# A change to a kernel

A Trainium2 kernel in raw Bass. Each change is traced through the code before it is run; then its result is given, and at the end why.

## The inputs

From the reference program:

~~~python
kernel_name = 'mk_macaron_d2_jaxref_r8_1c71b8'
~~~

The reference program's inputs, by name, type and shape:

~~~text
L0_attn_x: float32 [4, 512, 128]
L0_attn_wq: float32 [128, 128]
L0_attn_bq: float32 [128]
L0_attn_wk: float32 [128, 128]
L0_attn_bk: float32 [128]
L0_attn_wv: float32 [128, 128]
L0_attn_bv: float32 [128]
L0_attn_wo: float32 [128, 128]
L0_attn_bo: float32 [128]
L0_attn_rot_cos: float32 [512, 4]
L0_attn_rot_sin: float32 [512, 4]
L0_ffn_k0: bool [256, 512]
L0_ffn_k1: bool [512, 512]
L0_ffn_k2: bool [512, 128]
L0_ffn_s0: float32 []
L0_ffn_s1: float32 []
L0_ffn_s2: float32 []
L1_attn_W_write: float32 [128, 128]
L1_attn_W_read: float32 [128, 128]
L1_attn_W_beta: float32 [8, 128]
L1_attn_decay: float32 [8]
L1_ffn_Wqkv: float32 [6, 128, 3072]
L1_ffn_q_scale: float32 [6, 64]
L1_ffn_k_scale: float32 [6, 64]
L1_ffn_Wo: float32 [6, 1024, 128]
L1_ffn_ln_g: float32 [6, 128]
L1_ffn_ln_b: float32 [6, 128]
L1_ffn_W1: float32 [6, 128, 682]
L1_ffn_b1: float32 [6, 682]
L1_ffn_W2: float32 [6, 341, 128]
L1_ffn_b2: float32 [6, 128]
~~~

## The kernel

This version passes the check below. Parts that the changes do not touch are left out, as marked.

~~~python
from contextlib import ExitStack
import numpy as np
import concourse.bass as bass
from concourse import mybir
P = 128
F32 = mybir.dt.float32
BF16 = mybir.dt.bfloat16
U8 = mybir.dt.uint8
I32 = mybir.dt.int32
ALU = mybir.AluOpType
ACT = mybir.ActivationFunctionType
AXX = mybir.AxisListType.X
BATCH, SEQ, DIM = 4, 512, 128
TOKENS = BATCH * SEQ
TILES = SEQ // P
PER = BATCH * TILES
EPS = 1e-5
DEPTH, HEADS, DH, WIN = 6, 16, 64, 32
INNER = HEADS * DH
PAIRS = HEADS // 2
HALF = DH // 2
WINS = P // WIN
KEYS = 2 * WIN
HALO = WIN
FF = int(DIM * 4 * 2 / 3)
FFB = -(-FF // P)
# ... lines 27 to 31 left out
TOTAL = DEPTH * PER
# ... lines 33 to 36 left out
NORMS = 2 * HEADS + TILES
class Tile:
    def __init__(self, run, i, k):
# ... lines 40 to 42 left out
        self.parity = k // PER % 2
        self.layer = i * 2 + (run * DEPTH + k // PER)
        self.batch = i * (2 * BATCH) + (run * DEPTH * BATCH + k // TILES)
        self.col = EDGE + SPAN * self.g + self.t * P
class Rows:
    def __init__(self, run, i, m):
        self.m = i * (2 * BATCH) + (run * DEPTH * BATCH + m)
        self.g, self.parity = m % BATCH, m // BATCH % 2
        self.col = EDGE + SPAN * self.g
class Step:
    def __init__(self, run, i, k):
        self.k, self.run, self.i = k, run, i
# ... lines 55 to 61 stand in the diff
        m, odd = divmod(self.k - at, TILES)
        return Rows(self.run, self.i, m) if odd == 0 and 0 <= m < DEPTH * BATCH else None
    def chain_at(self, k):
        if k < TOTAL:
            at = k
        elif k in (TOTAL, TOTAL + 4):
            at = TOTAL + (k - TOTAL) // 4
        else:
            return None
        return self.i * PERIOD + (self.run * (TOTAL + 2) + at) if at >= 0 else None
    def merge(self):
        if self.k < 2:
            return self.run * DEPTH, 0, (2 * self.k, 2 * self.k + 1)
        if self.k % PER in (5, 9) and self.k // PER + 1 < DEPTH:
            first = 0 if self.k % PER == 5 else 2
            return self.i * 2 + (self.run * DEPTH + self.k // PER + 1), (self.k // PER + 1) % 2, (first, first + 1)
        return None
    def bias(self):
        if self.k == 2:
            return self.run * DEPTH, 0
        if self.k % PER == 13 and self.k // PER + 1 < DEPTH:
            return self.i * 2 + (self.run * DEPTH + self.k // PER + 1), (self.k // PER + 1) % 2
        return None
# ... lines 85 to 101 left out
def windowed_layers(nc, run, sem, Z, consts, dram):
    tag = f"w{run}"
    ident, ident_b, mask = consts["ident"], consts["ident_b"], consts["mask"]
    centre, mean_col = consts["centre"], consts["mean_col"]
    N0, M0, L0 = run * TOTAL, run * DEPTH * BATCH, run * DEPTH
    ctx = ExitStack()
    with ctx:
        def sb(name, shape, dt=F32):
            return ctx.enter_context(nc.sbuf_tensor(f"{tag}_{name}", shape, dt))
        def ps(name, shape):
            return ctx.enter_context(nc.psum_tensor(f"{tag}_{name}", shape, F32))
# ... lines 113 to 115 left out
        w_vo = sb("w_vo", [P, 2, 2, PAIRS, DIM])
# ... lines 117 to 119 left out
        b_h = sb("b_h", [P, 2, 2 * FFB])
# ... lines 121 to 124 left out
        turned = sb("turned", [P, 2, 2, INNER])
        sumsq = sb("sumsq", [P, NORMS])
        bits = sb("bits", [P, NORMS], I32)
        newton = sb("newton", [P, NORMS])
        halved = sb("halved", [P, NORMS])
        c_1_5 = sb("c_1_5", [P, NORMS])
        inv_norm = sb("inv_norm", [P, NORMS])
        rstd = sb("rstd", [P, TILES])
# ... lines 133 to 145 stand in the diff
        w_in = [sem("w_in_even"), sem("w_in_odd")]
# ... lines 147 to 174 stand in the diff
            def load_qk(l):
                sp.dma_start(w_qk[:, l % 2, :], dram["w_qk"][l]).then_inc(w_in[l % 2], 16)
            def load_vo(l):
                sp.dma_start(flat(w_vT[:]), dram["w_vT"][l]).then_inc(wvo_in, 16)
                sp.dma_start(flat(w_o[:]), dram["w_o"][l]).then_inc(wvo_in, 16)
            def load_feed_forward(l):
                sp.dma_start(flat(w_1[:, l % 2]), dram["w_1"][l]).then_inc(w2_in[l % 2], 16)
                sp.dma_start(flat(w_2[:, l % 2]), dram["w_2"][l]).then_inc(w2_in[l % 2], 16)
# ... lines 183 to 190 left out
            sp.wait_ge(pe_m, 4 * L0 + 4)
            load_vo(1)
            for l in range(2, DEPTH):
                sp.wait_ge(pe_m, 4 * (L0 + l))
                load_vo(l)
                sp.wait_ge(pe_k, N0 + PER * (l - 1))
# ... lines 197 to 200 left out
        def _(pe):
            def project(T, which, done):
                for c in range(2):
                    cols = slice(which * INNER + c * 512, which * INNER + (c + 1) * 512)
                    last = nc.tensor.matmul(ps_qk[:, c, :], Z[:, T.col:T.col + P], w_qk[:, T.parity, cols],
                                            start=True, stop=True)
                last.then_inc(done, 1)
            def turn(B, which, done):
                for p in range(PAIRS):
# ... lines 210 to 219 stand in the diff
                                     spread(mask[:, min(B.t, 1), :], 1, [P, HEADS // 2, KEYS]),
                                     start=True, stop=False, skip_group_check=True)
                for p in range(PAIRS):
                    for w in range(WINS):
                        col = B.t * P + w * WIN
                        for h in range(2):
                            rows = slice(DH * h, DH * h + DH)
                            last = nc.tensor.matmul(
                                ps_heads[w * WIN:(w + 1) * WIN, h * PAIRS + p, :],
# ... lines 229 to 254 stand in the diff
                if quarter:
                    pe.wait_ge(act_m, layer * 4 + quarter)
                if quarter == 0:
                    pe.wait_ge(wvo_in, layer * 32 + 32)
                rows = slice(DH * (quarter % 2), DH * (quarter % 2) + DH)
                for j in range(4):
                    p = quarter // 2 * 4 + j
# ... lines 262 to 271 stand in the diff
                    for i in range(FFB):
                        last = nc.tensor.matmul(ps_f[:], w_2[:, s.down.parity, i, :], hid[:, i, :], start=i == 0,
                                                stop=i == FFB - 1)
                    last.then_inc(pe_down, 1)
# ... lines 276 to 288 stand in the diff
                if s.merge():
                    layer, parity, quarters = s.merge()
                    merge(layer, parity, quarters[0])
                if s.bias():
                    layer, parity = s.bias()
                    pe.wait_ge(w2_in[parity], (layer - parity) * 24 + 48)
                    for i in range(2 * FFB):
                        last = nc.tensor.matmul(ps_f[:, i:i + 1], w_1[:, parity, i, :], vec[:, parity, 1:2],
                                                start=True, stop=True, skip_group_check=True)
                    last.then_inc(pe_bias, 1)
                if s.cen:
                    if s.down:
                        pe.wait_ge(dve_z, s.down.m + 1)
                    elif s.C:
                        pe.wait_ge(act_xt, s.C.n + 1)
                    pe.wait_ge(dve_y, s.cen.m + 1)
                    nc.tensor.matmul(ps_f[:], centre[:], Z[:, s.cen.col:s.cen.col + SEQ], start=True,
                                     stop=True).then_inc(pe_cen, 1)
                if s.gate:
                    pe.wait_ge(dve_xn, s.gate.m + 1)
                    gate(s.gate, 0)
                if s.up:
                    pe.wait_ge(act_gate, s.up.m * FFB + FFB)
                    up(s.up, 0)
            def place_2(s):
# ... lines 314 to 360 stand in the diff
                nc.tensor.matmul(ps_f[:], w_1[:, f.parity, FFB + i, :], xn[:], start=True, stop=True).then_inc(pe_gate, 1)
            def up(f, i):
                if i:
                    pe.wait_ge(dve_hid, f.m * FFB + i)
                nc.tensor.matmul(ps_f[:], w_1[:, f.parity, i, :], xn[:], start=True, stop=True).then_inc(pe_up, 1)
            def step(s):
                T, A, B, C, D = s.T, s.A, s.B, s.C, s.D
                if T:
                    if T.k % PER == 0:
                        pe.wait_ge(w_in[T.parity], (T.layer - T.parity) * 8 + 16)
                    if T.t == 0 and T.k >= PER:
                        pe.wait_ge(dve_z, T.batch - BATCH + 1)
# ... lines 373 to 386 stand in the diff
                    pe.wait_ge(act_px, D.n * 2 + 2)
                    if D.k % PER == 0:
                        pe.wait_ge(act_m, D.layer * 4 + 4)
                    if D.t == 0:
                        pe.wait_ge(dve_y, D.batch)
                    output(D, range(PAIRS // 2))
                if B:
                    pe.wait_ge(pool_qk, B.n * 2 + 2)
                    pe.wait_ge(act_tq, B.n + 1)
# ... lines 396 to 424 stand in the diff
        def _(act):
            def square(T, which, done):
                act.wait_ge(done, T.n + 1)
# ... lines 428 to 444 stand in the diff
                    act.wait_ge(pe_down, f.m)
                nc.scalar.activation(hid[:, i, :], ps_f[:], ACT.Identity,
                                     bias=b_h[:, f.parity, FFB + i:FFB + i + 1]).then_inc(act_gate, 1)
            def step(s):
# ... lines 449 to 463 stand in the diff
                    turned_k = ps_t[:, :, :].rearrange("p a (b q) -> p (a b) q", q=P)
                    nc.scalar.activation(kT[:, :, HALO + B.t * P:HALO + (B.t + 1) * P], turned_k,
                                         ACT.Copy).then_inc(act_tk, 1)
                if s.up:
# ... lines 468 to 475 stand in the diff
                if s.cen:
                    f = s.cen
                    act.wait_ge(pe_cen, f.m + 1)
                    nc.scalar.activation(xn_sq[:], ps_f[:], ACT.Square)
# ... lines 480 to 503 stand in the diff
            walk(act, run, step)
        @block.vector
        def _(dve):
            lower, upper = slice(0, 64), slice(64, P)
            nc.vector.memset(Z[:, 0:EDGE], 0.0)
            nc.vector.memset(Z[:, EDGE + BATCH * SPAN:], 0.0)
            ends = Z[:, EDGE:EDGE + BATCH * SPAN].rearrange("p (b t) -> p b t", b=BATCH)
            nc.vector.memset(ends[lower, :, SEQ:SPAN], 0.0)
# ... lines 512 to 514 left out
            def rotate(T, which):
                dve.wait_ge(act_sq, T.n * 2 + which + 1)
                if T.k:
                    dve.wait_ge(pool_add, T.n * 2 + (which - 1))
                cos = spread(rot_l[:, T.parity, which, 0, T.t, :], 1, [P, HEADS, DH])
                nc.vector.tensor_tensor(turned[:, which, 0, :].rearrange("p (h d) -> p h d", d=DH),
                                        flat(ps_qk[:]).rearrange("p (h d) -> p h d", d=DH), cos, ALU.mult)
                swapped = flat(ps_qk[:]).rearrange("p (h two d) -> p h two d", two=2, d=HALF)[:, :, ::-1, :]
                sin = spread(rot_l[:, T.parity, which, 1, T.t, :].rearrange("p (two d) -> p two d", two=2),
                             1, [P, HEADS, 2, HALF])
                nc.vector.tensor_tensor(turned[:, which, 1, :].rearrange("p (h two d) -> p h two d", two=2, d=HALF),
                                        swapped, sin, ALU.mult).then_inc(dve_turn, 1)
            def sum_squares(T, which):
                nc.vector.reduce_sum(sumsq[:, which * HEADS:(which + 1) * HEADS], squares[:, which, :]
                                     .rearrange("p (h d) -> p h d", d=DH), AXX).then_inc(dve_ss, 1)
            def hidden(f, i):
                dve.wait_ge(pe_up, f.m * FFB + i + 1)
                if i == 0:
                    dve.wait_ge(act_gelu, f.m + 1)
                nc.vector.scalar_tensor_tensor(hid[:, i, :], ps_f[:], b_h[:, f.parity, i:i + 1], hid[:, i, :],
# ... lines 535 to 544 stand in the diff
                    dve.wait_ge(dve_sum, C.n + 1)
# ... lines 546 to 551 stand in the diff
                    f = s.down
                    dve.wait_ge(pe_down, f.m + 1)
                    for half, at in ((lower, f.col), (upper, f.col + 1)):
                        rows = Z[half, at:at + SEQ]
                        last = nc.vector.scalar_tensor_tensor(rows, ps_f[half, :], vec[half, f.parity, VEC - 1:VEC], rows,
                                                              ALU.add, ALU.add)
                    last.then_inc(dve_z, 1)
                if s.y:
                    f = s.y
                    dve.wait_ge(pe_y, D.n + 1)
                    for half, at in ((lower, f.col), (upper, f.col + 1)):
                        rows = Z[half, at:at + SEQ]
                        last = nc.vector.tensor_tensor(rows, ps_y[half, :], rows, ALU.add)
# ... lines 565 to 579 stand in the diff
                if s.up:
                    hidden(s.up, 2)
                if s.bc:
                    f = s.bc
                    dve.wait_ge(pe_bc, f.m + 1)
                    nc.vector.scalar_tensor_tensor(xn[:], xn[:], vec[:, f.parity, 0:1], ps_f[:],
                                                   ALU.mult, ALU.mult).then_inc(dve_xn, 1)
                if s.cen:
                    f = s.cen
                    dve.wait_ge(pe_var, f.m + 1)
                    nc.vector.tensor_scalar(sumsq[:, 2 * HEADS:NORMS], ps_f[:, 0:TILES], EPS, None,
# ... lines 591 to 597 stand in the diff
                                            by_half(spread(neg_max[:], 2, [P, HEADS, KEYS])),
                                            ALU.add).then_inc(dve_sub, 1)
                if T:
                    sum_squares(T, 1)
                if s.chain is not None:
                    if T:
                        dve.wait_ge(dve_ss, T.n * 2 + 2)
                    if s.cen:
                        dve.wait_ge(dve_var, s.cen.m + 1)
# ... lines 607 to 614 left out
                    nc.vector.tensor_scalar(bits[:], bits[:], -1.0, float(ROOT_BITS),
                                            ALU.mult, ALU.add).then_inc(dve_guess, 1)
# ... lines 617 to 619 left out
        def _(pool):
            def fold_scale(layer, parity):
# ... lines 622 to 630 left out
                last.then_inc(pool_rot, 1)
            def add(T, B, which, turned_out):
                pool.wait_ge(dve_turn, T.n * 2 + which + 1)
                if B:
                    pool.wait_ge(turned_out, B.n + 1)
                nc.gpsimd.tensor_tensor(qk[:, T.odd, which, :], turned[:, which, 0, :], turned[:, which, 1, :],
                                        ALU.add).then_inc(pool_add, 1)
            def invert_roots(chain, bc):
                pool.wait_ge(dve_guess, chain + 1)
                y = bits[:].bitcast(F32)
                for k in range(NEWTONS):
# ... lines 642 to 648 left out
                    nc.gpsimd.tensor_tensor(newton[:], newton[:], c_1_5[:], ALU.add).then_inc(pool_newton, 1)
                    pool.wait_ge(pool_newton, at + 3)
                    if bc and k == NEWTONS - 1:
                        rows = slice(2 * HEADS, NORMS)
                        nc.gpsimd.tensor_tensor(rstd[:], newton[:, rows], y[:, rows], ALU.mult).then_inc(pool_rstd, 1)
                        pool.wait_ge(pool_rstd, bc.m + 1)
                    nc.gpsimd.tensor_tensor(inv_norm[:], newton[:], y, ALU.mult).then_inc(
                        pool_newton if k < NEWTONS - 1 else pool_inv, 1)
                    y = inv_norm[:]
                pool.wait_ge(pool_inv, chain + 1)
            def normalise(A, which):
                pool.wait_ge(pool_add, A.n * 2 + which + 1)
                heads = qk[:, A.odd, which, :].rearrange("p (h d) -> p h d", d=DH)
                inv = inv_norm[:, which * HEADS:(which + 1) * HEADS]
                nc.gpsimd.tensor_tensor(heads, heads, spread(inv, 2, [P, HEADS, DH]), ALU.mult).then_inc(pool_qk, 1)
            def step(s):
# ... lines 665 to 676 stand in the diff
                if T:
                    add(T, B, 1, pe_tk)
                if s.k % PER == 6 and s.k // PER + 1 < DEPTH:
                    fold_scale(s.i * 2 + (s.k // PER + 1), (s.k // PER + 1) % 2)
            pool.wait_ge(tab_in, 32 * run + 32)
            fold_scale(0, 0)
            nc.gpsimd.memset(c_1_5[:], 1.5)
# ... lines 684 to 686 left out
def rotary_tables():
    half = np.arange(0, DH, 2, dtype=np.float32)
# ... lines 689 to 693 left out
    both = lambda a, b: np.concatenate([a, b], -1)
    cos, sin = np.cos(freqs), np.sin(freqs)
    rows = []
    for s in (8.0 * scale, 1.0 / scale):
        rows.append([both(cos * s, cos * s), both(-sin * s, sin * s)])
    rows = np.array(rows).astype(np.float32)
    rows = rows.reshape(2, 2, TILES, P, DH).transpose(3, 0, 1, 2, 4)
# ... lines 701 to 707 left out
def layer_weights(i, depth=DEPTH):
    A = lambda n: np.asarray(i[f"L1_ffn_{n}"])[:depth]
# ... lines 710 to 721 left out
    out.update(w_1=w1, w_2=w2.reshape(depth, FFB, P, DIM).transpose(0, 2, 1, 3), vec=np.concatenate(cols, -1))
# ... lines 723 to 726 left out
GROUPS = DIM // D0
# ... lines 728 to 733 left out
def layer_norm(nc, run, sem, src, dst, consts, shifted=False):
# ... lines 735 to 737 left out
    with ExitStack() as ctx:
# ... lines 739 to 741 left out
        ps = ctx.enter_context(nc.psum_tensor(f"{tag}_ps", [P, 5, SEQ], F32))
        cen = ctx.enter_context(nc.sbuf_tensor(f"{tag}_cen", [P, TOKENS], F32)) if shifted else dst
        mean_s, cen_s, sq_s, var_s, std_s, inv_s, sel_s, rep_s, out_s = [
            sem(n) for n in ("mean", "cen", "sq", "var", "std", "inv", "sel", "rep", "out")]
# ... lines 746 to 761 left out
        def _(act):
            for b in range(BATCH):
                act.wait_ge(cen_s, base + b + 1)
                nc.scalar.activation(sq[:, b, :], cen[:, cols[b]], ACT.Square).then_inc(sq_s, 1)
            act.wait_ge(var_s, run + 1)
            nc.scalar.activation(std[:], ps[:, BATCH, :], ACT.Sqrt, bias=eps[:, 0:1]).then_inc(std_s, 1)
# ... lines 768 to 774 left out
        def _(dve):
            for b in range(BATCH):
                dve.wait_ge(mean_s, base + b + 1)
                nc.vector.tensor_tensor(cen[:, cols[b]], src[:, cols[b]], ps[:, b, :], ALU.subtract).then_inc(cen_s, 1)
# ... lines 779 to 789 left out
def sign_ffn(nc, run, sem, XT, xn, dram):
    tag = f"f{run}"
    with ExitStack() as ctx:
        def sb(name, shape, dt=F32):
            return ctx.enter_context(nc.sbuf_tensor(f"{tag}_{name}", shape, dt))
# ... lines 795 to 798 left out
        ps = ctx.enter_context(nc.psum_tensor(f"{tag}_ps", [P, 8, SEQ], F32))
        loaded, diff, ready = sem("loaded"), sem("diff"), sem("ready")
        pe_0, pe_1, pe_2, act_0, act_1, dve_x = [sem(n) for n in ("pe_0", "pe_1", "pe_2", "act_0", "act_1", "dve_x")]
# ... lines 802 to 845 left out
        def _(dve):
            dve.wait_ge(loaded, 64 * run + 64)
            nc.vector.tensor_tensor(w0[:], k0[:, 0, :], k0[:, 1, :], ALU.subtract).then_inc(diff, 1)
            nc.vector.tensor_scalar(w1[:], k1[:], 2.0, -1.0, ALU.mult, ALU.add).then_inc(ready, 1)
            nc.vector.tensor_scalar(w2[:], k2[:], 2.0, -1.0, ALU.mult, ALU.add).then_inc(ready, 1)
# ... lines 851 to 855 left out
            for c in range(BATCH):
# ... lines 857 to 859 left out
                nc.vector.scalar_tensor_tensor(cols, ps[:, 6 + c % 2, :], s_use[:, 2:3], cols,
                                               ALU.mult, ALU.add).then_inc(dve_x, 1)
# ... lines 862 to 869 left out
    last = (J0 - 1) * QPAIRS
# ... lines 871 to 878 left out
def mixed_attention(nc, tag, XT, xn, consts, dram):
    ident, one = consts["ident"], consts["one"]
    with ExitStack() as ctx:
        def sb(name, shape, dt=F32):
            return ctx.enter_context(nc.sbuf_tensor(f"{tag}_{name}", shape, dt))
        def sem(name):
            return ctx.enter_context(nc.semaphore(f"{tag}_{name}"))
# ... lines 886 to 899 left out
        pT = sb("pT", [P, 4, 2, SEQ])
# ... lines 901 to 904 left out
        ps = ctx.enter_context(nc.psum_tensor(f"{tag}_ps", [P, 8, SEQ], F32))
        loaded, cleared = sem("loaded"), sem("cleared")
        products, rotated, scaled = sem("products"), sem("rotated"), sem("scaled")
        pe_b, dve_b, pe_p, act_p, pe_v, dve_v = [sem(n) for n in ("pe_b", "dve_b", "pe_p", "act_p", "pe_v", "dve_v")]
        pe_ring, dve_ring, pe_st, act_e = [sem(n) for n in ("pe_ring", "dve_ring", "pe_st", "act_e")]
        pe_o, act_o, dve_r = [sem(n) for n in ("pe_o", "act_o", "dve_r")]
# ... lines 911 to 927 left out
        def _(pe):
# ... lines 929 to 931 left out
            for which in range(2):
                for g in range(GROUPS):
                    for r in range(QUADS):
                        col = which * GROUPS + g
# ... lines 936 to 949 left out
            for bh in range(BATCH * H0):
                for q in range(QUADS):
                    last = nc.tensor.matmul(
                        ps[32 * q:32 * q + 32, 0:V_BANKS, :].rearrange("p a (h d) -> p (a h) d", d=KB * D0)[:, bh, :],
                        xn[:, bh * TOK:(bh + 1) * TOK], w_v[:, :, q, :], start=True, stop=True,
                        skip_group_check=True)
# ... lines 956 to 1020 left out
        def _(act):
            act.wait_ge(dve_b, 1)
            for n in range(2 * GROUPS):
                act.wait_ge(pe_p, n + 1)
                which, g = n // GROUPS, n % GROUPS
                nc.scalar.activation((QT, KT)[which][:, :, g, :], ps[:, n % 4, :].rearrange("p (a t) -> p a t", t=TOK),
                                     ACT.Identity, bias=b_r[:, which, g:g + 1]).then_inc(act_p, 1)
# ... lines 1028 to 1116 left out
def mixed_weights(i):
    A = lambda n: np.asarray(i[f"L0_attn_{n}"])
    rows = lambda v: np.broadcast_to(v.reshape(1, -1), (P, v.size))
# ... lines 1120 to 1126 left out
def sign_weights(i):
    A = lambda n: np.asarray(i[f"L0_ffn_{n}"])
# ... lines 1129 to 1132 left out
CH, HD = 64, 8
DD = DIM // HD
HQ, HALVES = 4, 2
SUB = 32
# ... lines 1137 to 1149 left out
    at = USES.index(name)
# ... lines 1151 to 1173 left out
def delta_weights(i):
    A = lambda n: np.asarray(i[f"L1_attn_{n}"])
# ... lines 1176 to 1187 left out
def delta_memory(nc, tag, XT, xn, consts, weights):
    ident = consts["ident"]
    d_w, d_tab, fetched = weights
    with ExitStack() as ctx:
        def sb(name, shape, dt=F32):
            return ctx.enter_context(nc.sbuf_tensor(f"{tag}_{name}", shape, dt))
        def sem(name):
            return ctx.enter_context(nc.semaphore(f"{tag}_{name}"))
        tab, at = {}, 0
# ... lines 1197 to 1206 left out
        at = HD * CH + 2 * CH
# ... lines 1208 to 1223 left out
        T = sb("T", [P, HQ, 2, TILES, SUB])
# ... lines 1225 to 1230 left out
        S = sb("S", [P, 2, 2, HQ, SUB])
        kv = sb("kv", [P, 2, HQ * DD])
        oT = sb("oT", [P, 2, SEQ])
        ps = ctx.enter_context(nc.psum_tensor(f"{tag}_ps", [P, 8, 512], F32))
        mk = lambda names: [sem(n) for n in names.split()]
        cleared, pe_x, act_sq, dve_sum, act_root, dve_norm, dve_rk = mk("cleared pe_x act_sq dve_sum act_root dve_norm dve_rk")
# ... lines 1237 to 1240 left out
        act_x1, dve_x1, dve_y2, act_x2, dve_x2, act_xt = mk("act_x1 dve_x1 dve_y2 act_x2 dve_x2 act_xt")
        pe_s1, act_u, act_oi, pe_s2, dve_kv, dve_s, dve_o, pe_y, dve_y = mk("pe_s1 act_u act_oi pe_s2 dve_kv dve_s dve_o pe_y dve_y")
        block = ctx.enter_context(nc.Block())
        def bank(b, name, r):
            return ps[:, 2 * (ring_use(b, name) % 2) + r, :]
        def pair(b, name):
# ... lines 1247 to 1249 left out
        def _(pe):
# ... lines 1251 to 1304 left out
            def gram_blocks(b, t, q, hr):
                for a in range(4):
                    at, col = t * P + a * SUB, (q * TILES + t) * SUB
# ... lines 1308 to 1310 left out
                for a in range(4):
                    at, col = t * P + a * SUB, 256 + (q * TILES + t) * SUB
# ... lines 1313 to 1409 left out
            def state_step(b, n):
                t, rows = n // 2, slice(CH * (n % 2), CH * (n % 2) + CH)
# ... lines 1412 to 1426 left out
            def value_step(b, n):
                t, rows = n // 2, slice(CH * (n % 2), CH * (n % 2) + CH)
# ... lines 1429 to 1464 left out
            def levels(b):
                at = 0
                for l in range(NL):
# ... lines 1468 to 1472 left out
                    for g in range(2):
                        for q in range(2):
                            for t in range(TILES):
                                for r in range(2):
                                    for a in range(4):
                                        hr, s, col = 2 * g + r, a % 2, ((g * 2 + q) * TILES + t) * SUB
                                        last = nc.tensor.matmul(bank(b, f"W{l}", r)[group(shift(l, r, a)), col:col + SUB],
                                                                M_T[group(a), l % 2, hr, q, t, s * SUB:(s + 1) * SUB],
                                                                T[group(a), hr, q, t, :], start=True, stop=True,
                                                                skip_group_check=True)
# ... lines 1483 to 1495 left out
                    if l < NL - 1:
                        for g in range(2):
                            for q in range(2):
                                for t in range(TILES):
                                    for r in range(2):
                                        for a in range(4):
                                            hr, y, col = 2 * g + r, group(shift(l, r, a)), ((g * 2 + q) * TILES + t) * SUB
# ... lines 1503 to 1509 left out
                    for g in range(2):
                        for q in range(2):
                            for t in range(TILES):
                                for r in range(2):
                                    for a in range(4):
                                        hr, y, col = 2 * g + r, group(shift(l, r, a)), ((g * 2 + q) * TILES + t) * SUB
# ... lines 1516 to 1535 left out
        def _(act):
# ... lines 1537 to 1556 left out
            def take_values(b, n):
                rows = slice(CH * (n % 2), CH * (n % 2) + CH)
# ... lines 1559 to 1848 left out
def build(nc, dram, out):
    with ExitStack() as ctx:
        def sb(name, shape, dt=F32):
            return ctx.enter_context(nc.sbuf_tensor(name, shape, dt))
        XT, ZT = sb("XT", [P, TOKENS]), sb("ZT", [P, TOKENS + 2 * P])
        ident, ident_b, mean_w = sb("ident", [P, P]), sb("ident_b", [P, P], BF16), sb("mean_w", [P, P])
# ... lines 1855 to 1857 left out
        loaded, ready, stored, added, fetched = [
            ctx.enter_context(nc.semaphore(n)) for n in ("loaded", "ready", "stored", "added", "fetched")]
# ... lines 1860 to 1914 left out
~~~

## The check

Each version is built for the chip and then run in the instruction-level simulator with its race detector on. The run must end, and the outputs must be finite and agree with the reference within bounds. A version can fail by a data race, a semaphore race, a deadlock, NaN or inf, wrong values, a read of memory that it has not written, or a refusal by the build. The simulator fills memory that was never written with NaN and refuses most reads of bytes that still belong to an earlier tile. The race detector takes semaphore waits and drains, with what follows from them, as order. Queue order serves between TensorE's matmuls and transposes, except in the row-tile case below; on another engine it does not order a compute instruction's write after an earlier compute instruction's read, whatever the distance. It also counts as data races, when nothing orders them, two engines on one PSUM bank and 32-partition quadrant, reads included; two matmuls from different row tiles of one tiling mode into one bank and quadrant; and two Pool instructions in which different Q7 cores both read or both write the same 16 partitions, the cores being counted from each operand's start partition. A wait on an engine's compute instruction covers its earlier compute instructions. Most reads of SBUF or PSUM bytes last written under another tensor's name are refused, padding included.

## Change 1, to the kernel above

~~~diff
--- before.py
+++ after.py
@@ -55,7 +55,6 @@
         self.T, self.A, self.B, self.C, self.D = [self.tile(age) for age in range(5)]
         self.chain, self.chain_before = self.chain_at(k), self.chain_at(k - 1)
         self.y, self.cen, self.bc, self.gate, self.up, self.down = [self.rows(at) for at in range(7, 13)]
-        self.edge = self.B if self.B and self.B.t == 0 else None
     def tile(self, age):
         return Tile(self.run, self.i, self.k - age) if 0 <= self.k - age < TOTAL else None
     def rows(self, at):
@@ -133,13 +132,13 @@
         qk = sb("qk", [P, 2, 2, INNER])
         qT = sb("qT", [P, PAIRS, P])
         kT = sb("kT", [P, PAIRS, HALO + SEQ])
-        x_win = sb("x_win", [P, TILES * WINS + 2, DIM])
+        x_tok = sb("x_tok", [P, TILES, 2, DIM])
         probs = sb("probs", [P, HEADS, KEYS])
         neg_max = sb("neg_max", [P, HEADS])
         row_sum = sb("row_sum", [P, HEADS])
         row_inv = sb("row_inv", [P, HEADS])
-        pT = sb("pT", [P, PAIRS, P])
-        px = sb("px", [P, 2, 2, 2, PAIRS, WIN])
+        pT = sb("pT", [P, 2, HEADS, WIN])
+        px = sb("px", [P, WINS, HEADS, WIN])
         xn = sb("xn", [P, SEQ])
         xn_sq = sb("xn_sq", [P, SEQ])
         hid = sb("hid", [P, FFB, SEQ])
@@ -147,28 +146,26 @@
         wvo_in, tab_in, edged, cleared = sem("wvo_in"), sem("tab_in"), sem("edged"), sem("cleared")
         w2_in = [sem("w2_in_even"), sem("w2_in_odd")]
         pe_q, pe_k, pe_tq, pe_tk, pe_s = sem("pe_q"), sem("pe_k"), sem("pe_tq"), sem("pe_tk"), sem("pe_s")
-        pe_xt, pe_xe, pe_pt, pe_px, pe_y, pe_m = sem("pe_xt"), sem("pe_xe"), sem("pe_pt"), sem("pe_px"), sem("pe_y"), sem("pe_m")
+        pe_xt, pe_px, pe_y, pe_m = sem("pe_xt"), sem("pe_px"), sem("pe_y"), sem("pe_m")
         pe_cen, pe_var, pe_bc, pe_gate = sem("pe_cen"), sem("pe_var"), sem("pe_bc"), sem("pe_gate")
         pe_up, pe_down, pe_bias = sem("pe_up"), sem("pe_down"), sem("pe_bias")
-        act_sq, act_tq, act_tk, act_xt, act_pt = sem("act_sq"), sem("act_tq"), sem("act_tk"), sem("act_xt"), sem("act_pt")
-        act_px, act_exp, act_m, act_xe = sem("act_px"), sem("act_exp"), sem("act_m"), sem("act_xe")
+        act_sq, act_tq, act_tk, act_xt = sem("act_sq"), sem("act_tq"), sem("act_tk"), sem("act_xt")
+        act_px, act_exp, act_m = sem("act_px"), sem("act_exp"), sem("act_m")
         act_cen, act_gate, act_gelu = sem("act_cen"), sem("act_gate"), sem("act_gelu")
         dve_turn, dve_ss, dve_floor, dve_shift, dve_guess = [
             sem(s) for s in ("dve_turn", "dve_ss", "dve_floor", "dve_shift", "dve_guess")]
-        dve_max, dve_sub, dve_sum, dve_inv = sem("dve_max"), sem("dve_sub"), sem("dve_sum"), sem("dve_inv")
+        dve_max, dve_sub, dve_sum, dve_inv, dve_pt = sem("dve_max"), sem("dve_sub"), sem("dve_sum"), sem("dve_inv"), sem("dve_pt")
         dve_y, dve_var, dve_xn, dve_hid, dve_z, dve_bias = [
             sem(s) for s in ("dve_y", "dve_var", "dve_xn", "dve_hid", "dve_z", "dve_bias")]
         pool_rot, pool_add, pool_newton, pool_inv, pool_qk, pool_p, pool_rstd = [
             sem(s) for s in ("pool_rot", "pool_add", "pool_newton", "pool_inv", "pool_qk", "pool_p", "pool_rstd")]
         ps_qk = ps("ps_qk", [P, 2, 512])
-        ps_t = ps("ps_t", [P, 2, 512])
-        ps_s = ps("ps_s", [P, 2, 512])
+        ps_w = ps("ps_w", [P, 4, 512])
+        ps_t, ps_s = ps_w[:, 0:2, :], ps_w[:, 2:4, :]
         ps_y = ps("ps_y", [P, 512])
         ps_f = ps("ps_f", [P, 512])
         ps_heads = ps_s[:, :, :].rearrange("p a (h k) -> p (a h) k", k=KEYS)
         flat = lambda ap: ap.rearrange("p a b -> p (a b)")
-        def slot(C, w, h):
-            return TILES * WINS + w if h and w < 2 and C.t == 0 else WINS * C.t + w - 2 * h
         block = ctx.enter_context(nc.Block())
         @block.sync
         def _(sp):
@@ -210,10 +207,11 @@
                     last = nc.tensor.transpose(ps_t[:, p // 4, (p % 4) * P:(p % 4 + 1) * P],
                                                qk[:, B.odd, which, p * P:(p + 1) * P], ident[:])
                 last.then_inc(done, 1)
-            def windows(B, at, count, done):
-                for w in range(count):
-                    last = nc.tensor.transpose(ps_f[:, w * P:(w + 1) * P], Z[:, at + w * WIN:at + w * WIN + P], ident[:])
-                last.then_inc(done, 1)
+            def tokens(B):
+                for half in range(2):
+                    at = B.col - WIN * (1 - half)
+                    last = nc.tensor.transpose(ps_f[:, half * P:(half + 1) * P], Z[:, at:at + P], ident[:])
+                last.then_inc(pe_xt, 1)
             def scores(B):
                 for a in range(2):
                     nc.tensor.matmul(ps_s[:, a, :], ident_b[:],
@@ -229,26 +227,20 @@
                                 qT[rows, p, w * WIN:(w + 1) * WIN], kT[rows, p, col:col + KEYS],
                                 start=False, stop=True, skip_group_check=True)
                 last.then_inc(pe_s, 1)
-            def turn_probs(C):
-                for p in range(PAIRS):
-                    last = nc.tensor.transpose(ps_t[:, p // 4, (p % 4) * P:(p % 4 + 1) * P],
-                                               probs[:, 2 * p:2 * p + 2, :].rearrange("p h k -> p (h k)"), ident[:])
-                last.then_inc(pe_pt, 1)
-            def gather(C, half, bank):
-                for v in range(2):
-                    w = 2 * half + v
-                    for h in range(2):
-                        rows = slice(h * KEYS, (h + 1) * KEYS)
-                        last = nc.tensor.matmul(
-                            bank[:, h, v * 256:(v + 1) * 256].rearrange("p (a q) -> p a q", q=WIN),
-                            x_win[rows, slot(C, w, h), :], pT[rows, :, w * WIN:(w + 1) * WIN], start=True, stop=True)
+            def gather(C):
+                for half in range(2):
+                    for w in range(WINS):
+                        rows = slice(w * WIN, (w + 1) * WIN)
+                        last = nc.tensor.matmul(ps_w[:, w, :], x_tok[rows, C.t, half, :],
+                                                pT[rows, half].rearrange("p h q -> p (h q)"),
+                                                start=half == 0, stop=half == 1)
                 last.then_inc(pe_px, 1)
             def output(D, pairs):
                 for p in pairs:
                     for h in range(2):
                         last = nc.tensor.matmul(
-                            ps_y[:, D.t * P:(D.t + 1) * P].rearrange("p (a v q) -> p a v q", a=2, q=WIN),
-                            w_vo[:, D.parity, h, p, :], px[:, :, h, :, p, :],
+                            ps_y[:, D.t * P:(D.t + 1) * P].rearrange("p (w q) -> p w q", q=WIN),
+                            w_vo[:, D.parity, h, p, :], px[:, :, 2 * p + h, :],
                             start=p == 0 and h == 0, stop=p == PAIRS - 1 and h == 1, skip_group_check=True)
                 return last
             def merge(layer, parity, quarter):
@@ -262,10 +254,6 @@
                     last = nc.tensor.matmul(ps_f[:, j * P:(j + 1) * P], w_vT[rows, p, :], w_o[rows, p, :],
                                             start=True, stop=True, skip_group_check=True)
                 last.then_inc(pe_m, 1)
-            def tokens(s):
-                if s.C:
-                    pe.wait_ge(act_xt, s.B.n)
-                windows(s.B, s.B.col - WIN, WINS, pe_xt)
             def place_0(s):
                 if s.down:
                     pe.wait_ge(dve_hid, s.down.m * FFB + FFB)
@@ -276,13 +264,15 @@
                 elif s.B and s.k % TILES:
                     if s.gate:
                         pe.wait_ge(dve_xn, s.gate.m + 1)
+                    elif s.bc:
+                        pe.wait_ge(dve_var, s.bc.m + 1)
                     elif s.k == 6:
                         pe.wait_ge(act_m, L0 * 4 + 6)
-                    if s.k % TILES == 3:
-                        pe.wait_ge(act_xe, s.B.batch + 1)
-                    if s.k == 2:
+                    elif s.k == 2:
                         pe.wait_ge(act_m, L0 * 4 + 4)
-                    tokens(s)
+                    elif s.k == 3:
+                        pe.wait_ge(dve_bias, L0 + 1)
+                    tokens(s.B)
             def place_1(s):
                 if s.B and s.k % TILES:
                     pe.wait_ge(act_xt, s.B.n + 1)
@@ -314,47 +304,43 @@
                 if s.merge():
                     layer, parity, quarters = s.merge()
                     merge(layer, parity, quarters[1])
+                elif s.bc:
+                    broadcast(s)
+                if s.B and s.k % TILES == 0:
+                    if s.cen:
+                        pe.wait_ge(act_cen, s.cen.m + 1)
+                    tokens(s.B)
                 if s.gate:
                     gate(s.gate, 1)
                 if s.up:
                     up(s.up, 1)
             def place_3(s):
                 if s.cen:
+                    if s.B and s.k % TILES == 0:
+                        pe.wait_ge(act_xt, s.B.n + 1)
                     pe.wait_ge(act_cen, s.cen.m + 1)
                     for t in range(TILES):
                         last = nc.tensor.matmul(ps_f[:, t:t + 1], xn_sq[:, t * P:(t + 1) * P], mean_col[:],
                                                 start=True, stop=True, skip_group_check=True)
                     last.then_inc(pe_var, 1)
-                if s.bc:
-                    if s.merge():
-                        layer, parity, quarters = s.merge()
-                        pe.wait_ge(act_m, layer * 4 + quarters[1] + 1)
-                    elif s.bias():
-                        layer, parity = s.bias()
-                        pe.wait_ge(dve_bias, layer + 1)
-                    pe.wait_ge(dve_var, s.bc.m + 1)
-                    pe.wait_ge(pool_rstd, s.bc.m + 1)
-                    for t in range(TILES):
-                        last = nc.tensor.matmul(ps_f[:, t * P:(t + 1) * P], rstd[:, t:t + 1].broadcast_to([P, P]),
-                                                ident[:], start=True, stop=True, skip_group_check=True)
-                    last.then_inc(pe_bc, 1)
+                if s.bc and s.merge():
+                    layer, parity, quarters = s.merge()
+                    pe.wait_ge(act_m, layer * 4 + quarters[1] + 1)
+                    broadcast(s)
                 if s.gate:
                     gate(s.gate, 2)
                 if s.up:
                     up(s.up, 2)
-            def place_4(s):
-                if s.B and s.k % TILES == 0:
-                    if s.cen:
-                        pe.wait_ge(dve_var, s.cen.m + 1)
-                    tokens(s)
-                if s.edge:
-                    if s.gate:
-                        pe.wait_ge(act_gate, s.gate.m * FFB + FFB)
-                    elif s.k == 2:
-                        pe.wait_ge(dve_bias, L0 + 1)
-                    else:
-                        pe.wait_ge(act_xt, s.B.n + 1)
-                    windows(s.edge, s.edge.col - 3 * WIN, 2, pe_xe)
+            def broadcast(s):
+                if s.bias():
+                    layer, parity = s.bias()
+                    pe.wait_ge(dve_bias, layer + 1)
+                pe.wait_ge(dve_var, s.bc.m + 1)
+                pe.wait_ge(pool_rstd, s.bc.m + 1)
+                for t in range(TILES):
+                    last = nc.tensor.matmul(ps_f[:, t * P:(t + 1) * P], rstd[:, t:t + 1].broadcast_to([P, P]),
+                                            ident[:], start=True, stop=True, skip_group_check=True)
+                last.then_inc(pe_bc, 1)
             def gate(f, i):
                 if i:
                     pe.wait_ge(act_gate, f.m * FFB + i)
@@ -373,14 +359,10 @@
                     if A:
                         pe.wait_ge(dve_turn, T.n * 2)
                     project(T, 0, pe_q)
-                if D:
-                    if C:
-                        pe.wait_ge(dve_sub, C.n + 1)
-                    gather(D, 1, ps_s)
                 if B:
                     pe.wait_ge(pool_qk, B.n * 2 + 1)
                     if D:
-                        pe.wait_ge(act_px, D.n * 2 + 1)
+                        pe.wait_ge(act_px, D.n * 2 + 2)
                     turn(B, 0, pe_tq)
                 place_0(s)
                 if D:
@@ -396,29 +378,24 @@
                     turn(B, 1, pe_tk)
                 if D:
                     output(D, range(PAIRS // 2, PAIRS)).then_inc(pe_y, 1)
+                place_1(s)
                 if T:
                     pe.wait_ge(dve_turn, T.n * 2 + 1)
                     project(T, 1, pe_k)
-                place_1(s)
                 if C:
                     if B:
                         pe.wait_ge(act_tk, B.n + 1)
-                    pe.wait_ge(pool_p, C.n + 1)
-                    turn_probs(C)
+                    pe.wait_ge(dve_sub, C.n + 1)
+                    pe.wait_ge(dve_pt, C.n + 1)
+                    pe.wait_ge(act_xt, C.n + 1)
+                    gather(C)
                 place_2(s)
                 if B:
                     pe.wait_ge(act_tk, B.n + 1)
-                    if D:
-                        pe.wait_ge(act_px, D.n * 2 + 2)
-                    elif C:
-                        pe.wait_ge(dve_sub, C.n + 1)
+                    if C:
+                        pe.wait_ge(act_px, C.n * 2 + 1)
                     scores(B)
                 place_3(s)
-                if C:
-                    pe.wait_ge(act_pt, C.n + 1)
-                    pe.wait_ge(act_xt, C.n + 1)
-                    gather(C, 0, ps_t)
-                place_4(s)
             pe.wait_ge(edged, run + 1)
             walk(pe, run, step)
         @block.scalar
@@ -428,17 +405,17 @@
                 if T.k:
                     act.wait_ge(dve_ss, T.n * 2 + (which - 1))
                 nc.scalar.activation(squares[:, which, :], flat(ps_qk[:]), ACT.Square).then_inc(act_sq, 1)
-            def gathered(C, half, bank):
-                act.wait_ge(pe_px, C.n * 2 + half + 1)
-                nc.scalar.activation(px[:, half].rearrange("p h v a q -> p (h v a q)"), flat(bank[:]),
+            def gathered(C, half):
+                pair = slice(2 - 2 * half, 4 - 2 * half)
+                nc.scalar.activation(px[:, pair].rearrange("p w h q -> p (w h q)"), flat(ps_w[:, pair, :]),
                                      ACT.Copy).then_inc(act_px, 1)
             def merged(layer, parity, quarter):
                 act.wait_ge(pe_m, layer * 4 + quarter + 1)
                 nc.scalar.activation(flat(w_vo[:, parity, quarter % 2, quarter // 2 * 4:quarter // 2 * 4 + 4, :]), ps_f[:],
                                      ACT.Copy).then_inc(act_m, 1)
-            def tokens_out(B, C):
+            def tokens_out(B):
                 act.wait_ge(pe_xt, B.n + 1)
-                nc.scalar.activation(flat(x_win[:, WINS * B.t:WINS * (B.t + 1), :]), ps_f[:], ACT.Copy).then_inc(act_xt, 1)
+                nc.scalar.activation(flat(x_tok[:, B.t]), ps_f[:, 0:2 * P], ACT.Copy).then_inc(act_xt, 1)
             def gate(f, i):
                 act.wait_ge(pe_gate, f.m * FFB + i + 1)
                 if i == 0:
@@ -449,15 +426,13 @@
                 T, B, C, D = s.T, s.B, s.C, s.D
                 if T:
                     square(T, 0, pe_q)
-                if D:
-                    gathered(D, 1, ps_s)
                 if B:
                     act.wait_ge(pe_tq, B.n + 1)
                     if C:
                         act.wait_ge(pe_s, C.n + 1)
                     nc.scalar.activation(flat(qT[:]), flat(ps_t[:]), ACT.Copy).then_inc(act_tq, 1)
                     if s.k % TILES:
-                        tokens_out(B, C)
+                        tokens_out(B)
                     act.wait_ge(pe_tk, B.n + 1)
                     if s.k == B_LAG:
                         act.wait_ge(cleared, run + 1)
@@ -468,8 +443,6 @@
                     f = s.up
                     act.wait_ge(act_gate, f.m * FFB + FFB)
                     nc.scalar.activation(flat(hid[:]), flat(hid[:]), ACT.Gelu).then_inc(act_gelu, 1)
-                if T:
-                    square(T, 1, pe_k)
                 if s.merge():
                     layer, parity, quarters = s.merge()
                     merged(layer, parity, quarters[0])
@@ -480,24 +453,23 @@
                     nc.scalar.activation(xn[:], ps_f[:], ACT.Copy).then_inc(act_cen, 1)
                 if s.gate:
                     gate(s.gate, 0)
+                if T:
+                    square(T, 1, pe_k)
                 if C:
-                    act.wait_ge(pe_pt, C.n + 1)
-                    nc.scalar.activation(flat(pT[:]), flat(ps_t[:]), ACT.Copy).then_inc(act_pt, 1)
+                    act.wait_ge(pe_px, C.n + 1)
+                    if D:
+                        act.wait_ge(pe_y, D.n + 1)
+                    gathered(C, 0)
                 if s.merge():
                     merged(layer, parity, quarters[1])
+                if B and s.k % TILES == 0:
+                    tokens_out(B)
                 if s.gate:
                     gate(s.gate, 1)
+                if C:
+                    gathered(C, 1)
+                if s.gate:
                     gate(s.gate, 2)
-                if C:
-                    if D:
-                        act.wait_ge(pe_y, D.n + 1)
-                    gathered(C, 0, ps_t)
-                if B and s.k % TILES == 0:
-                    tokens_out(B, C)
-                if s.edge:
-                    act.wait_ge(pe_xe, s.edge.batch + 1)
-                    nc.scalar.activation(flat(x_win[:, TILES * WINS:TILES * WINS + 2, :]), ps_f[:, 0:2 * P],
-                                         ACT.Copy).then_inc(act_xe, 1)
                 if B:
                     act.wait_ge(dve_sub, B.n + 1)
                     nc.scalar.activation(probs[:], probs[:], ACT.Exp).then_inc(act_exp, 1)
@@ -535,10 +507,6 @@
                                                ALU.add, ALU.mult).then_inc(dve_hid, 1)
             def step(s):
                 T, A, B, C, D = s.T, s.A, s.B, s.C, s.D
-                if T:
-                    if T.k % PER == 0:
-                        dve.wait_ge(pool_rot, T.layer + 1)
-                    rotate(T, 0)
                 if C:
                     dve.wait_ge(act_exp, C.n + 1)
                     nc.vector.reduce_sum(row_sum[:], probs[:], AXX).then_inc(dve_sum, 1)
@@ -546,6 +514,16 @@
                     if D:
                         dve.wait_ge(pool_p, C.n)
                     nc.vector.reciprocal(row_inv[:], row_sum[:]).then_inc(dve_inv, 1)
+                if T:
+                    if T.k % PER == 0:
+                        dve.wait_ge(pool_rot, T.layer + 1)
+                    rotate(T, 0)
+                if C:
+                    dve.wait_ge(pool_p, C.n + 1)
+                    if D:
+                        dve.wait_ge(pe_px, D.n + 1)
+                    nc.vector.transpose(pT[:].rearrange("p a h q -> p h a q"),
+                                        probs[:].rearrange("p h (a k) -> p h a k", a=2)).then_inc(dve_pt, 1)
                 if T:
                     sum_squares(T, 0)
                 if s.down:
@@ -565,15 +543,15 @@
                     last.then_inc(dve_y, 1)
                 if s.up:
                     hidden(s.up, 0)
-                if T:
-                    rotate(T, 1)
-                if s.up:
-                    hidden(s.up, 1)
                 if s.bias():
                     layer, parity = s.bias()
                     dve.wait_ge(pe_bias, layer + 1)
                     nc.vector.tensor_tensor(b_h[:, parity, :], ps_f[:, 0:2 * FFB], vec[:, parity, 2:2 + 2 * FFB],
                                             ALU.add).then_inc(dve_bias, 1)
+                if T:
+                    rotate(T, 1)
+                if s.up:
+                    hidden(s.up, 1)
                 if B:
                     dve.wait_ge(pe_s, B.n + 1)
                     nc.vector.tensor_reduce(neg_max[:], ps_heads, AXX, ALU.max, negate=True).then_inc(dve_max, 1)
@@ -591,7 +569,7 @@
                                             ALU.add).then_inc(dve_var, 1)
                 if B:
                     if C:
-                        dve.wait_ge(pe_pt, C.n + 1)
+                        dve.wait_ge(dve_pt, C.n + 1)
                     dve.wait_ge(dve_max, B.n + 1)
                     by_half = lambda ap: ap.rearrange("p (h c) k -> p h c k", h=2)
                     nc.vector.tensor_tensor(probs[:].rearrange("p (c h) k -> p h c k", h=2), by_half(ps_heads),
@@ -665,12 +643,12 @@
                 T, A, B, C = s.T, s.A, s.B, s.C
                 if s.chain_before is not None:
                     invert_roots(s.chain_before, s.bc)
-                if T:
-                    add(T, B, 0, pe_tq)
                 if C:
                     pool.wait_ge(dve_inv, C.n + 1)
                     nc.gpsimd.tensor_tensor(probs[:], probs[:], spread(row_inv[:], 2, [P, HEADS, KEYS]),
                                             ALU.mult).then_inc(pool_p, 1)
+                if T:
+                    add(T, B, 0, pe_tq)
                 if A:
                     normalise(A, 0)
                     normalise(A, 1)
~~~

### Trace

**Step 1. Hunks in order.**
- `Step`: `edge` goes.
- SBUF: `x_win` becomes `x_tok [P,4,2,128]`; `pT` and `px` get new shapes.
- Semaphores: `pe_xe`, `pe_pt`, `act_pt`, `act_xe` go; `dve_pt` comes.
- PSUM: `ps_t`, `ps_s` become banks 0-1 and 2-3 of `ps_w`.
- PE: `tokens` transposes two 128-column views into `ps_f`; `gather` fills all four `ps_w` banks.
- `place_0` waits change; `place_2` takes the r=0 tokens and `broadcast`; `place_3` changes; `place_4` goes; `place_1` moves ahead of the K projection.
- ACT: `gathered` per bank pair; `square(T, 1)` later; `gathered(C, 1)` between gates 1 and 2.
- DVE: row sums before `rotate(T, 0)`, new transpose into `pT`, bias earlier.
- Pool: softmax scaling before `add(T, B, 0)`.

**Step 2. Space and shapes.** PSUM is 2+4+1+1 = 8 banks, as before. `x_win` had 18·128·4 = 9216 bytes per partition and `x_tok` has 4096; `pT` stays 4096 and `px` 8192. The space shrinks.

**Step 3. Does the new arithmetic match?** `probs[w*32+q, h, a*32+j]` transposed in 32×32 blocks lands at partition `w*32+j`, `pT[.., a, h, q]`, which fits the Trainium skill's page on VectorE (32×32 blocks only). `x_tok[w*32+j, t, half]` is token `col - 32*(1-half) + 32w + j`: half 0 is the preceding window, half 1 the window itself, matching keys 0-31 and 32-63. `px[:, w, head, q]` is read by `output` with head `2p+h`. The values agree.

**Step 4. Row tiles and accumulation in `gather`.** Window w uses rows 32w..32w+31 and bank w only, so different row tiles never share a bank. Per bank, half 0 has `start=True` and half 1 accumulates; nothing else starts in that bank between them. Closed by `ps_w[:, w, :]`.

**Step 5. `ps_w` reuse.** Before `gather(C)`, PE waits `act_tk` of B (banks 0-1 read out) and `dve_sub` of C (banks 2-3 read out). `scores(B)` waits `act_px, C.n*2+1`, which is `gathered(C, 0)` on banks 2-3. The next `turn(B, 0)` waits `act_px, D.n*2+2`, which is `gathered(.., 1)` on banks 0-1. Closed, with the tail covered by the same wait in front of `output`.

**Step 6. `probs`, `pT`, `px`, `x_tok`.** The transpose waits `pool_p, C.n+1` and `pe_px, D.n+1`; the next subtraction waits `dve_pt`. `px` is rewritten after `pe_y, D.n+1`. Slot `x_tok[t]` is rewritten after `pe_xt`, which PE issues after the gather of four tiles before. `gather` waits `act_xt, C.n+1`. Closed.

**Step 7. Cycles?** Pool scaling needs `dve_inv`, now before `rotate(T, 0)`. `broadcast` needs `dve_bias`, now before `rotate(T, 1)`, while `pe_bias` comes from `place_1`, ahead of `pe_k`. ACT's `cen` and gate 0 need only `place_1`, which precedes `project(T, 1)`. `hidden(1)` after `rotate(T, 1)` needs `up(1)` in `place_2`, whose wait is `hidden(0)`, earlier. No cycle found.

**Step 8. `ps_f`, first steps.** k=2 waits `act_m` 4 (run 0), k=3 waits `dve_bias`, and `place_1` waits `act_xt` at both. At k=4 the tokens of tile 2 are in `place_2`. Is the write at k=5 ordered after ACT reads them? No branch in `place_0` applies at k=5. However `turn(B, 0)` at k=5 waits `act_px` for D = tile 1, value 4. That is `gathered(C, 1)` of k=4, behind `tokens_out` on ACT. Closed. At k=5 the merge follows `act_xt`; k=6 waits `act_m` 6, the two quarters of layer 1. At k=7 the preceding tokens were waited for in k=6's `place_1`.

**Step 9. `ps_f`, k=8 and 9.** At k=8, `cen` waits `act_xt, C.n+1`; tokens wait `act_cen`; the variance waits `act_xt, B.n+1`. At k=9, `place_0` waits `dve_var, s.bc.m+1`; then tokens, `act_xt`, merge, `act_m`, and `broadcast` in `place_3`. Closed.

**Step 10. `ps_f`, k=10 to 11.** At k=10 `s.gate` is m=0. `place_0` waits `dve_xn` 1, then tokens; gates 0, 1, 2 follow in places 1, 2, 3. Gate 2 is PE's last write of that step. ACT reads it with `nc.scalar.activation(hid[:, i, :], ps_f[:], ACT.Identity, ...)`, which brings `act_gate` to 3.

At k=11, `up` is m=0, `gate` and `bc` are `None`, and 11 is none of 6, 2, 3. So `place_0` goes to `tokens(s.B)` with no wait of its own and overwrites `ps_f[:, 0:256]`. Does an earlier wait cover gate 2's reader, as in step 8?
- `act_px, D.n*2+2` with D = tile 7 is value 16: `gathered(C, 1)` of k=10. ACT's order is `gate(s.gate, 1)`, `gathered(C, 1)`, `gate(s.gate, 2)`. The waited instruction precedes the reader, so the read is not covered.
- `dve_turn, T.n*2` = 22 is `rotate(T, 1)` of k=10. It waits for `square(T, 1)`, also earlier on ACT than gate 2.
- `pool_qk, B.n*2+1` = 19 is `normalise(A, 0)` of k=10. Its chain needs `dve_inv` and `pool_add` of k=10, hence ACT's exp of k=9 and earlier squares; it reaches nothing after gate 2.
- T is tile 11, so `T.k % PER` and `T.t == 0` waits are absent.

The first wait on `act_gate` reaching 3 is `pe.wait_ge(act_gate, s.up.m * FFB + FFB)` in `place_1`, after the tokens. The removed code had `pe.wait_ge(act_xe, s.B.batch + 1)` at k%4 == 3, and its `place_4` waited for the full `act_gate` before the edge transposes. That order went with the edge block.

**Step 11. Does it count?** PE writes a bank and all quadrants that ACT may still read, with no semaphore between them. The Trainium skill's PSUM page says that the hardware does not arbitrate TensorE writes against ScalarE reads of one bank and quadrant, and raises a collision. It is also the same bytes, columns 0-255.

**Step 12. Remaining handovers.** At k=12 `down` waits `dve_hid` for all three blocks, covering `hidden(2)`; `cen` then waits `dve_z`. At k=13 `broadcast` waits `dve_bias`. These close. The k=10 to 11 gap recurs at each k%4 == 3 with a gate in the step before and a B.

**Step 13. Weighing.** The arithmetic, banks and cycles hold. The builder's handling of the four-dimensional transpose views is a small unknown. The missing order between ACT's gate 2 read and PE's token transposes exists on every schedule, first at k=11. The forecast is a data race on `ps_f`.

Verdict before the run: it fails with a data race (chance of passing: 7 in 100).

### Result

The version failed with a data race.

~~~text
PsumBankConflict: PSUM bank conflict (core 0): Activation READ(w0_ps_f) and the earlier PE WRITE(w0_ps_f) both use PSUM bank 7, partitions 0-31, and nothing orders them: the earlier instruction is PE instruction #2706 and engine Activation is only synchronized with PE instructions through #2694.
Prior Instruction I-5329 :  PE Matmult out=[dt.float32@w0_ps_f_set+128:[[512, 128], [1, 128]]] in=[dt.float32@ident_set:[[128, 128], [1, 128]], dt.float32@ZT_set+1250:[[2304, 128], [1, 128]]] start_tensor_calc=True stop_tensor_calc=True is_transpose=True tile_size=(128, 128) tile_position=(0, 0)  update:S[window_pe_xt]++1
Current Instruction I-13515 : ACT Activation wait:S[window_pe_gate]>=3 out=[dt.float32@w0_hid_set+1024:[[1536, 128], [1, 512]]] in=[dt.float32@w0_ps_f_set:[[512, 128], [1, 512]], dt.float32@w0_b_h_set+5:[[12, 128], [1, 1]], 1, 0] func=ActivationFunctionType.Identity  update:S[window_act_gate]++1
~~~

## Trying a fix

Step 10 found this fault. The Activation READ waiting for pe_gate 3 is gate 2 of k=10 into `hid+1024`; PE #2706 is the second token transpose of k=11, into `ps_f+128`. The repair must wait for `act_gate` 3 before `tokens(s.B)`.

~~~diff
--- before.py
+++ after.py
@@ -267,4 +267,6 @@
                     elif s.bc:
                         pe.wait_ge(dve_var, s.bc.m + 1)
+                    elif s.up:
+                        pe.wait_ge(act_gate, s.up.m * FFB + FFB)
                     elif s.k == 6:
                         pe.wait_ge(act_m, L0 * 4 + 6)
~~~

`s.up` holds from k=11 at every k%4 == 3, where `gate` and `bc` are `None`, so the new branch covers each recurrence. ACT reaches gate 2 from PE work of the step before, so the wait closes no cycle. It repeats the count that `place_1` already uses and takes no space. The other `ps_f` handovers each have a wait; a fault later than k=11 that this one hid remains the main risk. Chance of passing: 89 in 100.

The patched version passed the check.

The run confirms that the added `act_gate` wait closes the race, and the check finds no later fault behind it; the patched version was not run on a chip. The patch cures the fault. PE gives up starting the token transposes while ACT still reads gate 2, an overlap that is not allowed within one bank and quadrant. The same wait in `place_1` is then redundant wherever `place_0` has run it, but not without a `B`.

## Why change 1 failed

The check states the deciding rule: two engines on one PSUM bank and quadrant need an order. The Trainium skill's PSUM page adds that the hardware does not arbitrate.

Before the change, `place_4` at k=10 waited `pe.wait_ge(act_gate, s.gate.m * FFB + FFB)` before the edge transposes. ACT also ran gate 2 before `gathered(C, 0, ps_t)`, so the old wait `pe.wait_ge(act_px, D.n * 2 + 1)` in front of `turn(B, 0)` at k=11 covered the read as well. The change removed the first wait and moved gate 2 behind `gathered(C, 1)`, the last copy that `act_px` counts in that step, so neither order was left.

A chip would be harmed: a collision may occur, or gate values may be overwritten before they are read.

The trace in hindsight. The forecast was right, and step 10 decided it: it named the step, the buffer, both instructions and the values 16, 22 and 19, which recount from the code.

Step 12's claim that the gap recurs at later k%4 == 3 was not shown by the failing run, which stopped at the first; the added wait covers those steps too. Step 13's doubt about the builder and the four-dimensional transpose views is settled by the patched version's pass.

To carry over. When a block that shared a PSUM bank is removed, list the waits that stood in it and ask which other write of that bank relied on them. When reads are reordered on one engine, a wait on an earlier instruction no longer covers a read moved behind it.
